# Routing the expert-selection transfers (tokens, experts, picked matrices, diagonal blocks) through the sync queue instead of the scalar queue

A Trainium2 kernel in raw Bass, reviewed for correctness before it was run.

## The reference

~~~python
import numpy as np
import jax
import jax.numpy as jnp
def _softmax(x, axis=-1):
    return jax.nn.softmax(x, axis=axis)
def _gelu(x):
    return jax.nn.gelu(x, approximate=True)
def _silu(x):
    return jax.nn.silu(x)
def _sigmoid(x):
    return jax.nn.sigmoid(x)
def _layernorm(x, axis=-1, eps=1e-05):
    m = jnp.mean(x, axis=axis, keepdims=True)
    v = jnp.var(x, axis=axis, keepdims=True)
    return (x - m) / jnp.sqrt(v + eps)
def _scatter_add(tgt, idx, src, axis=0):
    return tgt.at[idx].add(src)
def _segment_sum(src, seg, n):
    return jax.ops.segment_sum(src, seg, n)
kernel_name = 'mk_cond_resid_d2_seqx_r8_1b612b'
def setup_inputs(seed: int=0):
    np.random.seed(seed)
    _w = jnp.asarray
    def _rec_inputs():
        import jax
        import jax.numpy as jnp
        _rk = jax.random.key(seed)
        x = -0.000125 + 0.9999 * jax.random.normal(jax.random.fold_in(_rk, 1), (64, 32, 512), jnp.float32)
        _lenS = 32 - jax.random.randint(jax.random.fold_in(_rk, 7), (64,), 0, max(1, 32 // 4) + 1, jnp.int32)
        _lenS2 = 32 - jax.random.randint(jax.random.fold_in(_rk, 8), (64,), 0, max(1, 32 // 4) + 1, jnp.int32)
        condB_codebook = -0.0625 + 0.715345 * jax.random.normal(jax.random.fold_in(_rk, 11), (64,), jnp.float32)
        itok_B_0_15 = jax.random.randint(jax.random.fold_in(_rk, 12), (64,), 0, 16, jnp.int32)
        return (x, condB_codebook, itok_B_0_15)
    x, condB_codebook, itok_B_0_15 = _rec_inputs()
    def _L0_cond_setup():
        import jax, jax.numpy as jnp
        import numpy as np
        GROUP = 128
        LORA_ALPHA = 32.0
        LORA_RANK = 64
        key = jax.random.key(seed)
        k1, k2, k3, k4 = jax.random.split(key, 4)
        O, I = (512, 512)
        x = jax.random.normal(k1, (4, 256, I), dtype=jnp.float32)
        weight = jax.random.normal(k2, (O, I), dtype=jnp.float32) * 0.02
        wg = weight.reshape(O, I // GROUP, GROUP)
        scale_log = jnp.log(jnp.clip(jnp.max(jnp.abs(wg), axis=2, keepdims=True), 1e-05))
        codebook = jnp.array([-1.0, -0.25, 0.0, 1.0], dtype=jnp.float32)
        lora_A = jax.random.normal(k3, (LORA_RANK, I), dtype=jnp.float32) * 0.02
        lora_B = jax.random.normal(k4, (O, LORA_RANK), dtype=jnp.float32) * 0.02
        return {'x': x, 'weight': weight, 'scale_log': scale_log, 'codebook': codebook, 'lora_A': lora_A, 'lora_B': lora_B}
    _L0_cond_all = _L0_cond_setup()
    _L0_cond_in = {k: v for k, v in _L0_cond_all.items() if k in ('weight', 'scale_log', 'lora_A', 'lora_B')}
    del _L0_cond_all
    def _L1_cond_setup():
        import jax, jax.numpy as jnp
        import numpy as np
        B, C, T = (64, 32, 512)
        S, D = (16, 32)
        key = jax.random.key(seed)
        k1, k2, k3 = jax.random.split(key, 3)
        x = jax.random.normal(k1, (B, C, T), dtype=jnp.float32)
        condition = jax.random.randint(k2, (B,), 0, S, dtype=jnp.int64)
        bound = float(np.sqrt(6.0 / C))
        weights = jax.random.uniform(k3, (S, C, D), dtype=jnp.float32, minval=-bound, maxval=bound)
        return {'x': x, 'condition': condition, 'weights': weights}
    _L1_cond_all = _L1_cond_setup()
    _L1_cond_in = {k: v for k, v in _L1_cond_all.items() if k in ('weights',)}
    del _L1_cond_all
    return {'x': x, 'condB_codebook': condB_codebook, 'itok_B_0_15': itok_B_0_15, 'L0_cond_weight': _L0_cond_in['weight'], 'L0_cond_scale_log': _L0_cond_in['scale_log'], 'L0_cond_lora_A': _L0_cond_in['lora_A'], 'L0_cond_lora_B': _L0_cond_in['lora_B'], 'L1_cond_weights': _L1_cond_in['weights']}
def reference(x, condB_codebook, itok_B_0_15, L0_cond_weight, L0_cond_scale_log, L0_cond_lora_A, L0_cond_lora_B, L1_cond_weights):
    import jax
    import jax.numpy as jnp
    def _L0_cond_ref(x, weight, scale_log, codebook, lora_A, lora_B):
        import jax, jax.numpy as jnp
        import numpy as np
        GROUP = 128
        LORA_ALPHA = 32.0
        LORA_RANK = 64
        O, I = weight.shape
        lora_delta = lora_B @ lora_A * (LORA_ALPHA / LORA_RANK)
        cb = codebook / jnp.clip(jnp.max(jnp.abs(codebook)), 1e-08)
        scale = jnp.exp(scale_log)
        wg = (weight + lora_delta).reshape(O, I // GROUP, GROUP)
        normalized = wg / scale
        thresholds = (cb[:-1] + cb[1:]) * 0.5
        idx = jnp.searchsorted(thresholds, normalized, side='left')
        quantized = cb[idx]
        w = jax.lax.stop_gradient(quantized - normalized) + normalized
        w_q = (w * scale).reshape(O, I)
        w_eff = w_q + lora_delta
        return x @ w_eff.T
    def _L1_cond_ref(x, condition, weights):
        import jax, jax.numpy as jnp
        import numpy as np
        B, C, T = (64, 32, 512)
        S, D = (16, 32)
        W = weights[condition]
        return jnp.einsum('bct,bcd->bdt', x, W)
    x = x + _L0_cond_ref(x, L0_cond_weight, L0_cond_scale_log, condB_codebook, L0_cond_lora_A, L0_cond_lora_B)
    x = x + _L1_cond_ref(x, itok_B_0_15, L1_cond_weights)
    return x
_drawn_inputs = setup_inputs
def setup_inputs(seed=0):
    import zlib
    import numpy as np
    out = dict(_drawn_inputs(seed))
    spreads = {}
    factors = {}
    for name, (base, spread) in spreads.items():
        noise = np.random.default_rng([zlib.crc32(name.encode()), seed]).standard_normal(out[name].shape)
        drawn = base * np.exp(spread * noise) if base else spread * noise
        out[name] = jnp.asarray(drawn.astype(out[name].dtype))
    for name, factor in factors.items():
        out[name] = (out[name] * factor).astype(out[name].dtype)
    return out
~~~

## The kernel before

This version passed the check below.

~~~python
from contextlib import ExitStack
import concourse.bass as bass
from concourse import mybir
ALU = mybir.AluOpType
ACT = mybir.ActivationFunctionType
F32 = mybir.dt.float32
F32R = mybir.dt.float32r
I32 = mybir.dt.int32
AX_X = mybir.AxisListType.X
P = 128
BIG = 1.5e38
SLOTS = 8
LORA_SCALE = 32.0 / 64.0
LOG2E = 1.4426950408889634
LN2_HI = 0.693359375
LN2_LO = -2.12194440e-4
ROUND = 1.5 * 2.0 ** 23 + 127.0
EXP_COEFFS = [1 / 5040.0, 1 / 720.0, 1 / 120.0, 1 / 24.0, 1 / 6.0, 0.5, 1.0]
def build(nc, x, codebook, tokens, weight, scale_log, lora_a, lora_b, experts, out):
    B, C, T = x.shape
    O, I = weight.shape
    R = lora_a.shape[0]
    L = codebook.shape[0]
    G = scale_log.shape[1]
    NE = experts.shape[0]
    PB = P // C
    RT = B * C // P
    OC = O // P
    IC = I // P
    HALVES = 2
    HO = O // HALVES
    UH = OC // HALVES
    NB_OUT = 3
    ST = 4
    LT = 2
    PE_SLOTS = (4, 0)
    EARLY_PE = 4
    EARLY = 12
    TURN_AT = (12, 14)
    DVE_TILES = ()
    assert G == IC and T == I and L == 64
    x_rows = x.rearrange("b c t -> (b c) t").rearrange("(r p) t -> p r t", p=P)
    out_rows = out.rearrange("b c t -> (b c) t").rearrange("(r p) t -> p r t", p=P)
    picked_dram = nc.dram_tensor("picked_dram", (B, C * C), F32, kind="Internal").ap()
    with ExitStack() as ctx:
        def sb(name, shape, dt=F32):
            return ctx.enter_context(nc.sbuf_tensor(name, shape, dt))
        def bank(name, shape):
            return ctx.enter_context(nc.psum_tensor(name, shape, F32))
        def sem(name):
            return ctx.enter_context(nc.semaphore(name))
        x_sb = sb("x_sb", [P, RT, T])
        w_sb = sb("w_sb", [P, OC, I])
        la_sb = sb("la_sb", [R, I])
        lb_sb = sb("lb_sb", [P, OC, R])
        slog = sb("slog", [P, OC, G])
        cb_raw = sb("cb_raw", [P, L])
        tok_sb = sb("tok_sb", [NE, B], I32)
        experts_sb = sb("experts_sb", [NE, C * C])
        expert_no = sb("expert_no", [NE, 1], I32)
        expert_f = sb("expert_f", [NE, 1])
        takes = sb("takes", [NE, B])
        picked = sb("picked", [B, C * C])
        blocks = sb("blocks", [P, RT, P])
        ident = sb("ident", [P, P])
        cb = sb("cb", [P, L])
        half_cb = sb("half_cb", [P, L])
        cbmax = sb("cbmax", [P, 2])
        tree = sb("tree", [P, L + 1])
        used = sb("used", [P, L])
        unused = sb("unused", [P, L])
        level = sb("level", [P, L])
        held = sb("held", [P, L + 1])
        step = sb("step", [P, L])
        step_up = sb("step_up", [P, L])
        key = sb("key", [P, L])
        match = sb("match", [P, SLOTS, L])
        junk = sb("junk", [P, L])
        top = sb("top", [P, SLOTS])
        top_step = sb("top_step", [P, SLOTS])
        top_hi = sb("top_hi", [P, SLOTS], F32R)
        top_lo = sb("top_lo", [P, SLOTS], F32R)
        step_diag = sb("step_diag", [P, max(PE_SLOTS), 2, P], F32R)
        base = sb("base", [P, 1])
        count = sb("count", [P, 1])
        count_i = sb("count_i", [P, 1], I32)
        warm_sb = sb("warm_sb", [P, 1])
        NSC = OC * G
        e_x = sb("e_x", [P, NSC])
        e_t = sb("e_t", [P, NSC])
        e_k = sb("e_k", [P, NSC])
        e_r = sb("e_r", [P, NSC])
        e_2k = sb("e_2k", [P, NSC])
        e_p = sb("e_p", [P, 2, NSC])
        scale = sb("scale", [P, OC, G])
        rscale = sb("rscale", [P, OC, G])
        scale_diag = sb("scale_diag", [P, OC, G, P])
        HI = UH * I
        lbt = sb("lbt", [R, O])
        norm = sb("norm", [P, HI])
        passed = sb("passed", [P, max(PE_SLOTS), HI], F32R)
        jump = sb("jump", [P, 4, HI])
        acc = sb("acc", [P, HI])
        diff = acc
        quant = w_sb
        m_hi = sb("m_hi", [P, IC, O], F32R)
        m_lo = sb("m_lo", [P, IC, O], F32R)
        z_hi = sb("z_hi", [P, RT, IC, P], F32R)
        z_lo = sb("z_lo", [P, RT, IC, P], F32R)
        z_sb = x_sb
        out_sb = x_sb
        delta_ps = bank("delta_ps", [P, UH, I])
        turn_ps = bank("turn_ps", [P, IC, P])
        z_ps = [bank(f"z_ps{i}", [P, IC, P]) for i in range(2)]
        out_ps = bank("out_ps", [P, NB_OUT, 512])
        picked_ps = out_ps[0:B, 0:2]
        lora_in = sem("lora_in")
        slog_in = sem("slog_in")
        cb_in = sem("cb_in")
        tok_in = sem("tok_in")
        w_in = [sem(f"w_in{u}") for u in range(OC)]
        XD = RT // LT
        x_in = [sem(f"x_in{i}") for i in range(XD)]
        experts_in = sem("experts_in")
        takes_ready = sem("takes_ready")
        experts_ready = sem("experts_ready")
        blocks_clear = sem("blocks_clear")
        picked_ready = sem("picked_ready")
        pool_step = sem("pool_step")
        ident_ready = sem("ident_ready")
        blocks_ready = sem("blocks_ready")
        lbt_turned = sem("lbt_turned")
        lbt_ready = sem("lbt_ready")
        delta_ready = sem("delta_ready")
        delta_used = sem("delta_used")
        picked_copied = sem("picked_copied")
        picked_out = sem("picked_out")
        scale_ready = sem("scale_ready")
        scale_diag_ready = sem("scale_diag_ready")
        steps_split = sem("steps_split")
        step_diag_ready = sem("step_diag_ready")
        passed_ready = sem("passed_ready")
        steps_summed = sem("steps_summed")
        sum_used = sem("sum_used")
        quant_ready = sem("quant_ready")
        warm = sem("warm")
        z_copied = sem("z_copied")
        turned = sem("turned")
        m_hi_ready = sem("m_hi_ready")
        m_lo_ready = sem("m_lo_ready")
        z_ready = sem("z_ready")
        z_hi_ready = sem("z_hi_ready")
        z_lo_ready = sem("z_lo_ready")
        z_lo_dve = sem("z_lo_dve")
        out_ready = sem("out_ready")
        out_copied = sem("out_copied")
        stored = sem("stored")
        dve_step = sem("dve_step")
        search_step = sem("search_step")
        block = ctx.enter_context(nc.Block())
        @block.sync
        def _(sp):
            sp.dma_start(slog[:], scale_log.rearrange("(u p) g one -> p u (g one)", p=P)).then_inc(slog_in, 16)
            sp.dma_start(lb_sb[:], lora_b.rearrange("(u p) r -> p u r", p=P)).then_inc(lora_in, 16)
            sp.dma_start(la_sb[:], lora_a).then_inc(lora_in, 16)
            def load_w(u):
                sp.dma_start(w_sb[:, u], weight[u * P:(u + 1) * P]).then_inc(w_in[u], 16)
            def load_x(i):
                rows = slice(i * LT, (i + 1) * LT)
                sp.dma_start(x_sb[:, rows], x_rows[:, rows]).then_inc(x_in[i], 16)
            load_w(0)
            load_w(1)
            for i in range(XD):
                load_x(i)
                if i == XD // 2:
                    load_w(2)
                    load_w(3)
            for n in range(HALVES * RT // ST):
                h, r = n // (RT // ST), n % (RT // ST) * ST
                sp.wait_ge(out_copied, (n + 1) * ST)
                sp.dma_start(out_rows[:, r:r + ST, h * HO:(h + 1) * HO],
                             out_sb[:, r:r + ST, h * HO:(h + 1) * HO]).then_inc(stored, 16)
            sp.wait_ge(stored, 16 * (HALVES * RT // ST))
        @block.gpsimd
        def _(pool):
            nc.gpsimd.memset(ident[:], 0.0).then_inc(pool_step, 1)
            pool.wait_ge(pool_step, 1)
            nc.gpsimd.affine_select(out=ident[:], in_=ident[:], compare_op=ALU.not_equal, fill=1.0, base=0,
                                    pattern=[[-1, P]], channel_multiplier=1).then_inc(ident_ready, 1)
            nc.gpsimd.iota(expert_no[:], [[0, 1]], base=0, channel_multiplier=1).then_inc(pool_step, 1)
            pool.wait_ge(pool_step, 2)
            nc.gpsimd.tensor_copy(expert_f[:], expert_no[:]).then_inc(pool_step, 1)
            pool.wait_ge(pool_step, 3)
            pool.wait_ge(tok_in, 16)
            nc.gpsimd.tensor_scalar(takes[:], tok_sb[:], expert_f[:, 0:1], None, ALU.is_equal).then_inc(takes_ready, 1)
            pool.wait_ge(experts_in, 16)
            diagonal = experts_sb[:, 0:C * C:C + 1]
            nc.gpsimd.tensor_scalar(diagonal, diagonal, 1.0, None, ALU.add).then_inc(experts_ready, 1)
            nc.gpsimd.memset(blocks[:], 0.0).then_inc(blocks_clear, 1)
            pool.wait_ge(scale_ready, 1)
            for u in range(OC):
                for g in range(G):
                    nc.gpsimd.tensor_scalar(scale_diag[:, u, g], ident[:], scale[:, u, g:g + 1], None,
                                            ALU.mult).then_inc(scale_diag_ready, 1)
            for r in range(RT):
                if r not in DVE_TILES:
                    pool.wait_ge(z_copied, r + 1)
                    flat = z_hi[:, r].rearrange("p i n -> p (i n)")
                    nc.gpsimd.tensor_tensor(z_lo[:, r].rearrange("p i n -> p (i n)"), z_sb[:, r],
                                            flat.bitcast(F32), ALU.subtract).then_inc(z_lo_ready, 1)
        @block.scalar
        def _(act):
            act.dma_start(cb_raw[:], codebook.rearrange("(o l) -> o l", o=1).broadcast_to([P, L])
                          ).then_inc(cb_in, 16)
            act.dma_start(tok_sb[:], tokens.rearrange("(o b) -> o b", o=1).broadcast_to([NE, B])).then_inc(tok_in, 16)
            act.dma_start(experts_sb[:], experts.rearrange("e c d -> e (c d)")).then_inc(experts_in, 16)
            act.wait_ge(ident_ready, 1)
            nc.scalar.activation(warm_sb[:], ident[:, 0:1], ACT.Copy).then_inc(warm, 1)
            act.wait_ge(lbt_turned, 1)
            nc.scalar.activation(lbt[:], turn_ps[0:R].rearrange("p a b -> p (a b)"), ACT.Copy,
                                 scale=LORA_SCALE).then_inc(lbt_ready, 1)
            act.wait_ge(picked_ready, 1)
            nc.scalar.activation(picked[:], picked_ps.rearrange("b k n -> b (k n)"), ACT.Copy).then_inc(picked_copied, 1)
            act.wait_ge(picked_copied, 1)
            act.wait_ge(blocks_clear, 1)
            act.dma_start(picked_dram, picked[:]).then_inc(picked_out, 16)
            act.wait_ge(picked_out, 16)
            for q in range(PB):
                act.dma_start(blocks[q * C:(q + 1) * C, :, q * C:(q + 1) * C],
                              picked_dram.rearrange("(r q) (c d) -> q c r d", q=PB, c=C)[q]
                              ).then_inc(blocks_ready, 16)
            act.wait_ge(steps_split, 2)
            for s in range(max(PE_SLOTS)):
                for part, top_part in enumerate((top_hi, top_lo)):
                    nc.scalar.activation(step_diag[:, s, part], ident[:], ACT.Copy,
                                         scale=top_part[:, s:s + 1].bitcast(F32)).then_inc(step_diag_ready, 1)
            def high_z(r):
                act.wait_ge(z_ready, r + 1)
                nc.scalar.activation(z_hi[:, r], z_ps[r % 2][:], ACT.Copy).then_inc(z_hi_ready, 1)
                nc.scalar.activation(z_sb[:, r], z_ps[r % 2][:].rearrange("p i n -> p (i n)"), ACT.Copy
                                     ).then_inc(z_copied, 1)
            def high_m(u):
                act.wait_ge(turned, u + 1)
                nc.scalar.activation(m_hi[:, :, u * P:(u + 1) * P], turn_ps[:], ACT.Copy).then_inc(m_hi_ready, 1)
            def copy_out(n):
                h, r = n // RT, n % RT
                act.wait_ge(out_ready, n + 1)
                nc.scalar.activation(out_sb[:, r, h * HO:(h + 1) * HO], out_ps[:, n % NB_OUT, 0:HO],
                                     ACT.Copy).then_inc(out_copied, 1)
            for r in range(EARLY):
                high_z(r)
            high_m(0)
            high_m(1)
            for r in range(RT):
                if r + EARLY < RT:
                    high_z(r + EARLY)
                copy_out(r)
                if r == TURN_AT[0]:
                    high_m(2)
                if r == TURN_AT[1]:
                    high_m(3)
            for n in range(RT, 2 * RT):
                copy_out(n)
        @block.tensor
        def _(pe):
            pe.wait_ge(ident_ready, 1)
            pe.wait_ge(lora_in, 32)
            for u in range(OC):
                last = nc.tensor.transpose(turn_ps[0:R, u, :], lb_sb[:, u, :], ident[:])
            last.then_inc(lbt_turned, 1)
            def delta(u):
                if u == 0:
                    pe.wait_ge(lbt_ready, 1)
                if u == UH:
                    pe.wait_ge(sum_used, 1)
                nc.tensor.matmul(delta_ps[:, u % UH], lbt[:, u * P:(u + 1) * P], la_sb[:], start=True,
                                 stop=True).then_inc(delta_ready, 1)
            def sum_steps():
                pe.wait_ge(delta_used, 1)
                for s in range(PE_SLOTS[0]):
                    pe.wait_ge(step_diag_ready, 2 * (s + 1))
                    pe.wait_ge(passed_ready, s + 1)
                    for part in range(2):
                        for v in range(UH):
                            last = nc.tensor.matmul(delta_ps[:, v], step_diag[:, s, part],
                                                    passed[:, s, v * I:(v + 1) * I],
                                                    start=(s == 0 and part == 0),
                                                    stop=(s == PE_SLOTS[0] - 1 and part == 1))
                last.then_inc(steps_summed, 1)
            def make_z(r):
                pe.wait_ge(x_in[r // (RT // XD)], 16)
                if r == 0:
                    pe.wait_ge(blocks_ready, 16 * PB)
                if r >= 2:
                    pe.wait_ge(z_copied, r - 1)
                for i in range(IC):
                    last = nc.tensor.matmul(z_ps[r % 2][:][:, i, :], x_sb[:, r, i * P:(i + 1) * P], blocks[:, r, :],
                                            start=True, stop=True)
                last.then_inc(z_ready, 1)
            def turn(u):
                pe.wait_ge(quant_ready, u // UH + 1)
                if u == 0:
                    pe.wait_ge(scale_diag_ready, OC * G)
                if u >= 1:
                    pe.wait_ge(m_lo_ready, u)
                own = slice(u * P, (u + 1) * P)
                for i in range(IC):
                    chunk = slice(i * P, (i + 1) * P)
                    nc.tensor.matmul(turn_ps[:, i, :], quant[:, u, chunk], scale_diag[:, u, i], start=True, stop=False)
                    if i == u:
                        nc.tensor.matmul(turn_ps[:, i, :], ident[:], ident[:], start=False, stop=False)
                    last = nc.tensor.matmul(turn_ps[:, i, :], la_sb[:, chunk], lbt[:, own], start=False, stop=True)
                last.then_inc(turned, 1)
            def product(n):
                h, r = n // RT, n % RT
                if r == 0:
                    pe.wait_ge(m_hi_ready, (h + 1) * UH)
                    pe.wait_ge(m_lo_ready, (h + 1) * UH)
                if h == 0:
                    pe.wait_ge(z_hi_ready, r + 1)
                    if r in DVE_TILES:
                        pe.wait_ge(z_lo_dve, sum(t <= r for t in DVE_TILES))
                    else:
                        pe.wait_ge(z_lo_ready, sum(t not in DVE_TILES for t in range(r + 1)))
                if n >= NB_OUT:
                    pe.wait_ge(out_copied, n - NB_OUT + 1)
                dst = out_ps[:, n % NB_OUT, 0:HO]
                cols = slice(h * HO, (h + 1) * HO)
                k = 0
                for i in range(IC):
                    for zz, mm in ((z_lo, m_hi), (z_hi, m_lo), (z_hi, m_hi)):
                        last = nc.tensor.matmul(dst, zz[:, r, i, :], mm[:, i, cols], start=(k == 0),
                                                stop=(k == 3 * IC - 1))
                        k += 1
                last.then_inc(out_ready, 1)
            pe.wait_ge(takes_ready, 1)
            pe.wait_ge(experts_ready, 1)
            for k in range(2):
                last = nc.tensor.matmul(picked_ps[:, k], takes[:], experts_sb[:, k * 512:(k + 1) * 512],
                                        start=True, stop=True)
            last.then_inc(picked_ready, 1)
            delta(0)
            delta(1)
            for r in range(EARLY_PE):
                make_z(r)
            sum_steps()
            for r in range(EARLY_PE, EARLY):
                make_z(r)
            delta(2)
            delta(3)
            turn(0)
            turn(1)
            for r in range(RT):
                if r + EARLY < RT:
                    make_z(r + EARLY)
                product(r)
                if r == TURN_AT[0]:
                    turn(2)
                if r == TURN_AT[1]:
                    turn(3)
            for n in range(RT, 2 * RT):
                product(n)
        @block.vector
        def _(dve):
            done = [0]
            def run(ins):
                done[0] += 1
                ins.then_inc(dve_step, 1)
                return done[0]
            def need(n):
                dve.wait_ge(dve_step, n)
            V = nc.vector
            dve.wait_ge(slog_in, 16)
            s_in = slog[:].rearrange("p u g -> p (u g)")
            a = run(V.tensor_scalar(e_x[:], s_in, -87.0, 88.0, ALU.max, ALU.min))
            dve.wait_ge(cb_in, 16)
            b = run(V.tensor_reduce(cbmax[:, 0:1], cb_raw[:], AX_X, ALU.max, apply_absolute_value=True))
            need(a)
            a = run(V.tensor_scalar(e_t[:], e_x[:], LOG2E, ROUND, ALU.mult, ALU.add))
            need(b)
            b = run(V.tensor_scalar(cbmax[:, 1:2], cbmax[:, 0:1], 1e-8, None, ALU.max))
            need(a)
            a = run(V.tensor_scalar(e_k[:], e_t[:], ROUND, None, ALU.subtract))
            need(b)
            b = run(V.reciprocal(cbmax[:, 0:1], cbmax[:, 1:2]))
            need(a)
            a = run(V.scalar_tensor_tensor(e_r[:], e_k[:], -LN2_HI, e_x[:], ALU.mult, ALU.add))
            need(b)
            b = run(V.tensor_scalar(cb[:], cb_raw[:], cbmax[:, 0:1], None, ALU.mult))
            need(a)
            a = run(V.scalar_tensor_tensor(e_r[:], e_k[:], -LN2_LO, e_r[:], ALU.mult, ALU.add))
            need(b)
            b = run(V.tensor_scalar(half_cb[:], cb[:], 0.5, None, ALU.mult))
            run(V.tensor_scalar(e_2k[:].bitcast(I32), e_t[:].bitcast(I32), 23, None, ALU.logical_shift_left))
            run(V.memset(tree[:, 0:1], -BIG))
            run(V.memset(tree[:, L:L + 1], BIG))
            run(V.memset(held[:, 0:1], 0.0))
            need(b)
            b = run(V.tensor_tensor(tree[:, 1:L], half_cb[:, 0:L - 1], half_cb[:, 1:L], ALU.add))
            need(a)
            a = run(V.tensor_scalar(e_p[:, 0], e_r[:], EXP_COEFFS[0], None, ALU.mult))
            n_exp = 1
            s = L // 4
            while s >= 1:
                nodes, low, high = tree[:, s:L:2 * s], tree[:, 0:L:2 * s], tree[:, 2 * s:L + 1:2 * s]
                need(b)
                b = run(V.tensor_tensor(nodes, nodes, low, ALU.max))
                need(a)
                a = run(V.scalar_tensor_tensor(e_p[:, n_exp % 2], e_p[:, (n_exp - 1) % 2], EXP_COEFFS[n_exp],
                                               e_r[:], ALU.add, ALU.mult))
                n_exp += 1
                need(b)
                b = run(V.tensor_tensor(nodes, nodes, high, ALU.min))
                s //= 2
            while n_exp < len(EXP_COEFFS):
                need(a)
                a = run(V.scalar_tensor_tensor(e_p[:, n_exp % 2], e_p[:, (n_exp - 1) % 2], EXP_COEFFS[n_exp],
                                               e_r[:], ALU.add, ALU.mult))
                n_exp += 1
            need(b)
            b = run(V.tensor_tensor(used[:], tree[:, 0:L], tree[:, 1:L + 1], ALU.is_lt))
            need(a)
            scale_flat = scale[:].rearrange("p u g -> p (u g)")
            a = run(V.scalar_tensor_tensor(scale_flat, e_p[:, (n_exp - 1) % 2], 1.0, e_2k[:], ALU.add, ALU.mult))
            need(b)
            b = run(V.tensor_scalar(unused[:], used[:], -1.0, 1.0, ALU.mult, ALU.add))
            b2 = run(V.tensor_tensor(level[:], used[:], cb[:], ALU.mult))
            k1 = run(V.tensor_scalar(key[:], used[:], 2 * BIG, -BIG, ALU.mult, ALU.add))
            need(a)
            a = run(V.reciprocal(rscale[:].rearrange("p u g -> p (u g)"), scale_flat))
            dve.sem_inc(scale_ready, 1)
            need(b2)
            b = run(V.tensor_tensor_scan(held[:, 1:L + 1], unused[:], level[:], 0.0, ALU.mult, ALU.add))
            need(k1)
            k1 = run(V.tensor_tensor(key[:], key[:], tree[:, 0:L], ALU.min))
            need(b)
            b = run(V.tensor_tensor(step[:], held[:, 1:L + 1], held[:, 0:L], ALU.subtract))
            need(k1)
            k1 = run(V.max(top[:], key[:]))
            need(b)
            b = run(V.scalar_tensor_tensor(step_up[:], tree[:, 0:L], -BIG, step[:], ALU.is_gt, ALU.mult))
            need(k1)
            k1 = run(V.tensor_tensor(
                match[:], top[:].rearrange("p (s o) -> p s o", o=1).broadcast_to([P, SLOTS, L]),
                key[:].rearrange("p (o l) -> p o l", o=1).broadcast_to([P, SLOTS, L]), ALU.is_equal))
            run(V.scalar_tensor_tensor(junk[:], tree[:, 0:L], -BIG, step[:], ALU.is_equal, ALU.mult,
                                       accum_out=base[:]))
            c = run(V.tensor_reduce(count[:], used[:], AX_X, ALU.add))
            need(k1)
            k1 = run(V.tensor_tensor(
                match[:], match[:], step_up[:].rearrange("p (o l) -> p o l", o=1).broadcast_to([P, SLOTS, L]),
                ALU.mult))
            need(c)
            c = run(V.tensor_copy(count_i[:], count[:]))
            need(k1)
            slots_known = run(V.tensor_reduce(top_step[:], match[:], AX_X, ALU.add))
            need(slots_known)
            n = run(V.tensor_copy(top_hi[:], top_step[:]))
            need(n)
            V.tensor_tensor(top_lo[:], top_step[:], top_hi[:].bitcast(F32), ALU.subtract).then_inc(steps_split, 2)
            need(c)
            n_used = dve.value_load(count_i[0:1, 0:1], min_val=1, max_val=L)
            def quantize(h):
                units = slice(h * UH, (h + 1) * UH)
                for u in range(h * UH, (h + 1) * UH):
                    dve.wait_ge(w_in[u], 16)
                dve.wait_ge(delta_ready, (h + 1) * UH)
                w_flat = w_sb[:, units].rearrange("p u i -> p (u i)")
                n = run(V.tensor_tensor(w_flat, w_flat, delta_ps[:].rearrange("p u i -> p (u i)"), ALU.add))
                need(n)
                n = run(V.tensor_tensor(
                    norm[:].rearrange("p (k i) -> p k i", i=I // G), w_flat.rearrange("p (k i) -> p k i", i=I // G),
                    rscale[:, units].rearrange("p u (g o) -> p (u g) o", o=1).broadcast_to([P, UH * G, I // G]),
                    ALU.mult))
                if h == 0:
                    dve.sem_inc(delta_used, 1)
                need(n)
                for s in range(PE_SLOTS[h]):
                    V.tensor_scalar(passed[:, s], norm[:], top[:, s:s + 1], None, ALU.is_gt).then_inc(passed_ready, 1)
                mine = range(PE_SLOTS[h], SLOTS)
                added = {}
                def step_over(s):
                    if s - 4 in added:
                        need(added[s - 4])
                    return run(V.tensor_scalar(jump[:, s % 4], norm[:], top[:, s:s + 1], top_step[:, s:s + 1],
                                               ALU.is_gt, ALU.mult))
                j = {s: step_over(s) for s in mine[0:3]}
                need(j[mine[1]])
                a = run(V.scalar_tensor_tensor(acc[:], jump[:, mine[0] % 4], base[:, 0:1], jump[:, mine[1] % 4],
                                               ALU.add, ALU.add))
                added[mine[0]] = added[mine[1]] = a
                for s in mine[2:]:
                    if s + 1 in mine:
                        j[s + 1] = step_over(s + 1)
                    need(max(j[s], a))
                    a = added[s] = run(V.tensor_tensor(acc[:], acc[:], jump[:, s % 4], ALU.add))
                if PE_SLOTS[h]:
                    need(a)
                    dve.wait_ge(steps_summed, 1)
                    a = run(V.tensor_tensor(acc[:], acc[:], delta_ps[:].rearrange("p u i -> p (u i)"), ALU.add))
                need(a)
                if PE_SLOTS[h]:
                    dve.sem_inc(sum_used, 1)
                with dve.If(n_used > SLOTS + 1):
                    first = h * (2 * L + 1)
                    V.memset(acc[:], 0.0).then_inc(search_step, 1)
                    with dve.Fori(0, L) as k:
                        V.tensor_scalar(jump[:, 0], norm[:], tree[:, bass.ds(k, 1)], step[:, bass.ds(k, 1)],
                                        ALU.is_gt, ALU.mult).then_inc(search_step, 1)
                        dve.wait_ge(search_step, k * 2 + (first + 2))
                        V.tensor_tensor(acc[:], acc[:], jump[:, 0], ALU.add).then_inc(search_step, 1)
                        dve.wait_ge(search_step, k * 2 + (first + 3))
                n = run(V.tensor_tensor(diff[:], acc[:], norm[:], ALU.subtract))
                need(n)
                V.tensor_tensor(quant[:, units].rearrange("p u i -> p (u i)"), diff[:], norm[:],
                                ALU.add).then_inc(quant_ready, 1)
            def low_m(u):
                dve.wait_ge(m_hi_ready, u + 1)
                cols = slice(u * P, (u + 1) * P)
                V.tensor_tensor(m_lo[:, :, cols], turn_ps[:], m_hi[:, :, cols].bitcast(F32),
                                ALU.subtract).then_inc(m_lo_ready, 1)
            def low_z(r):
                dve.wait_ge(z_copied, r + 1)
                V.tensor_tensor(z_lo[:, r].rearrange("p i n -> p (i n)"), z_sb[:, r],
                                z_hi[:, r].rearrange("p i n -> p (i n)").bitcast(F32),
                                ALU.subtract).then_inc(z_lo_dve, 1)
            quantize(0)
            low_m(0)
            low_m(1)
            quantize(1)
            low_m(2)
            low_m(3)
INPUTS = ["x", "condB_codebook", "itok_B_0_15", "L0_cond_weight", "L0_cond_scale_log", "L0_cond_lora_A",
          "L0_cond_lora_B", "L1_cond_weights"]
def kernel(**inputs):
    import numpy as np
    import concourse.bacc as bacc
    from concourse.bass_utils import run_bass_kernel_spmd
    nc = bacc.Bacc("TRN2", target_bir_lowering=False, num_devices=1)
    arrays, args = {}, []
    for name in INPUTS:
        a = np.ascontiguousarray(inputs[name])
        arrays[f"in_{name}"] = a
        args.append(nc.dram_tensor(f"in_{name}", a.shape, mybir.dt.from_np(a.dtype), kind="ExternalInput").ap())
    shape = inputs["x"].shape
    args.append(nc.dram_tensor("out_0", shape, F32, kind="ExternalOutput").ap())
    build(nc, *args)
    r = run_bass_kernel_spmd(nc, [arrays], core_ids=[0])
    return r.results[0]["out_0"]
~~~

## The change

The change takes the token and expert loads, the store of the picked matrices to DRAM and the four block reloads off the scalar engine's instruction stream and issues them from the sync engine. The token and expert loads now come first in that stream. The DRAM round trip is woven around the second x load, so the scalar engine no longer stalls on DMA completions and can go on to the step diagonals and the z copies. The remaining x and weight loads follow the block loads.

~~~diff
--- before.py
+++ after.py
@@ -159,8 +159,10 @@
         search_step = sem("search_step")
         block = ctx.enter_context(nc.Block())
         @block.sync
         def _(sp):
+            sp.dma_start(tok_sb[:], tokens.rearrange("(o b) -> o b", o=1).broadcast_to([NE, B])).then_inc(tok_in, 16)
+            sp.dma_start(experts_sb[:], experts.rearrange("e c d -> e (c d)")).then_inc(experts_in, 16)
             sp.dma_start(slog[:], scale_log.rearrange("(u p) g one -> p u (g one)", p=P)).then_inc(slog_in, 16)
             sp.dma_start(lb_sb[:], lora_b.rearrange("(u p) r -> p u r", p=P)).then_inc(lora_in, 16)
             sp.dma_start(la_sb[:], lora_a).then_inc(lora_in, 16)
             def load_w(u):
@@ -169,9 +171,19 @@
                 rows = slice(i * LT, (i + 1) * LT)
                 sp.dma_start(x_sb[:, rows], x_rows[:, rows]).then_inc(x_in[i], 16)
             load_w(0)
             load_w(1)
-            for i in range(XD):
+            load_x(0)
+            sp.wait_ge(picked_copied, 1)
+            sp.dma_start(picked_dram, picked[:]).then_inc(picked_out, 16)
+            load_x(1)
+            sp.wait_ge(picked_out, 16)
+            sp.wait_ge(blocks_clear, 1)
+            for q in range(PB):
+                sp.dma_start(blocks[q * C:(q + 1) * C, :, q * C:(q + 1) * C],
+                             picked_dram.rearrange("(r q) (c d) -> q c r d", q=PB, c=C)[q]
+                             ).then_inc(blocks_ready, 16)
+            for i in range(2, XD):
                 load_x(i)
                 if i == XD // 2:
                     load_w(2)
                     load_w(3)
@@ -211,25 +223,15 @@
         @block.scalar
         def _(act):
             act.dma_start(cb_raw[:], codebook.rearrange("(o l) -> o l", o=1).broadcast_to([P, L])
                           ).then_inc(cb_in, 16)
-            act.dma_start(tok_sb[:], tokens.rearrange("(o b) -> o b", o=1).broadcast_to([NE, B])).then_inc(tok_in, 16)
-            act.dma_start(experts_sb[:], experts.rearrange("e c d -> e (c d)")).then_inc(experts_in, 16)
             act.wait_ge(ident_ready, 1)
             nc.scalar.activation(warm_sb[:], ident[:, 0:1], ACT.Copy).then_inc(warm, 1)
             act.wait_ge(lbt_turned, 1)
             nc.scalar.activation(lbt[:], turn_ps[0:R].rearrange("p a b -> p (a b)"), ACT.Copy,
                                  scale=LORA_SCALE).then_inc(lbt_ready, 1)
             act.wait_ge(picked_ready, 1)
             nc.scalar.activation(picked[:], picked_ps.rearrange("b k n -> b (k n)"), ACT.Copy).then_inc(picked_copied, 1)
-            act.wait_ge(picked_copied, 1)
-            act.wait_ge(blocks_clear, 1)
-            act.dma_start(picked_dram, picked[:]).then_inc(picked_out, 16)
-            act.wait_ge(picked_out, 16)
-            for q in range(PB):
-                act.dma_start(blocks[q * C:(q + 1) * C, :, q * C:(q + 1) * C],
-                              picked_dram.rearrange("(r q) (c d) -> q c r d", q=PB, c=C)[q]
-                              ).then_inc(blocks_ready, 16)
             act.wait_ge(steps_split, 2)
             for s in range(max(PE_SLOTS)):
                 for part, top_part in enumerate((top_hi, top_lo)):
                     nc.scalar.activation(step_diag[:, s, part], ident[:], ACT.Copy,
~~~

## The check

The check is the build for the chip, then a run in the instruction-level simulator with its race detector on. The run must end, and the outputs must be finite and agree with the reference within bounds. The ways it can end:

A. it passes
B. a data race: two accesses to the same memory (SBUF, PSUM or DRAM) that nothing orders, a PSUM bank conflict among them
C. a semaphore race: a wait that different increments can meet, or an increment or clear that is not ordered with a wait and can change what the wait sees
D. deadlock or hang: instructions wait on each other for ever, whether the build finds the cycle, the simulator stops, or the run times out
E. NaN or inf turns up in an output or on the way
F. wrong values: finite, but they differ from the reference by more than the check allows
G. a read of memory that was never written or still holds another tile's data, or an access out of bounds
H. the build refuses the kernel: no space, an operand or instruction that the hardware rules do not allow, or a check of the builder such as low-precision accumulation
I. the chip stops the program with an error

## The review, before the run

**Deadlock on the sync stream (main new risk).** Sync now stops at `sp.wait_ge(picked_copied, 1)` with x loads 1..7 and w 2..3 not yet issued.
- `picked_copied` comes from ScalarE, after `ident_ready`, `lbt_turned` and `picked_ready`.
- `lbt_turned` needs `ident_ready` and `lora_in` 32. Both lora loads are issued before the wait.
- `picked_ready` needs `takes_ready` and `experts_ready`. GpSimd raises these after `tok_in` and `experts_in`, whose DMAs are now the first two on sync.
- On TensorE the picked matmuls precede `delta(0)` and every `make_z`, so nothing in the chain needs x, w or blocks.
- `blocks_clear` follows `experts_ready` on GpSimd and comes before its `scale_ready` wait.

No cycle exists.

**Later streams.** ScalarE next waits for `steps_split`, which VectorE reaches from `slog_in` and `cb_in` alone. The `slog` load precedes the new waits on sync, and `cb_raw` stays on ScalarE. `quantize(0)` needs w 0 and 1, also issued before the waits. `quantize(1)` needs w 2 and 3, issued later by a stream that by then waits on nothing further.

**Load coverage.** RT = 64*32/128 = 16, LT = 2, XD = 8. `load_x(0)`, `load_x(1)` and `range(2, XD)` issue each index once. `XD // 2` = 4 lies in that range, so w 2 and 3 are still loaded.

**`picked`.** ScalarE writes it, and the sync DMA reads it after `picked_copied`. Nothing rewrites it, so dropping ScalarE's own wait exposes no reader.

**`picked_dram`.** The store increments `picked_out` by 16. Sync waits for the full 16 before issuing any of the four reads. `load_x(1)` in between has its own semaphore, `x_in[1]`, and cannot fill that count.

**`blocks`.** The GpSimd memset is ordered by `sp.wait_ge(blocks_clear, 1)` before the four DMA writes. The writes go to disjoint partitions, q*32 to q*32+31. TensorE waits for `16 * PB` = 64, the total of all four, so no partial sum can satisfy it.

**PSUM reuse, the place deserving the least trust.** `picked_ps` is banks 0 and 1 of `out_ps`, and `product(0)` and `product(1)` overwrite them with no `out_copied` wait. ScalarE's read of `picked_ps` must come first. The old order ran through ScalarE's self-wait and its block DMAs. Now it runs `picked_copied` → sync wait → block DMAs → `blocks_ready` 64 → TensorE in `make_z(0)`, well before any product. The edge is preserved.

**Other hazards that might have leaned on ScalarE's old waits.**
- `ident`, read for `step_diag`, is covered by the direct `ident_ready` wait.
- `turn_ps` reuse after the `lbt` read is covered by `lbt_ready` in `delta(0)`.
- In-place `z_sb = x_sb`: x load → `x_in` → TensorE → `z_ready` → ScalarE write, unchanged.
- `copy_out` over `z_sb`: GpSimd's read → `z_lo_ready` → `product` → `out_ready`, unchanged.
- `z_ps` reuse still goes through `z_copied >= r - 1`; `out_ps` still goes through `out_copied`.

**Semaphores.** `tok_in`, `experts_in` and `picked_out` have one DMA each and waits of 16. `picked_copied` and `blocks_clear` have one increment each, with the wait moved to sync. No increment is duplicated or left on both engines.

**DMA legality.** These are plain non-casting copies, which either hardware-DGE queue accepts; the Trainium skill's page "DMA: Bandwidth & Descriptors" ties casts and accumulation to GpSimd. Shapes are the ones already used. Each block load has 32*16 = 512 runs of 128 bytes, far below the per-engine descriptor limit.

**Values.** No arithmetic, layout or dtype changes, and every buffer is still written before it is read.

A 95%, B 2%, C 0.5%, D 1.5%, E 0.2%, F 0.3%, G 0.2%, H 0.2%, I 0.1%.

Forecast: A

## The result

The version passed the check.

## Which parts matter

Each of these was run through the same check:

- the change without its part at lines 163 to 163 (from `sp.dma_start(slog[:], scale_log.rearrange("(u p) g one -> p u (g one)"`) of the kernel before: deadlocked ("DeadlockException: Deadlock detected! / simulate(): machine quiescent with 31 timeline(s) still parked — deadlock: /   core 0 I-1036: parked on SemWait { wait: SyncWait { sync_type: semaphore, id: 126, ant_name: Some("delta_ready"), wait_mode: sem_ge_imm, wait_value: Some(2), wait_reg: None }, receive_overhead_ns: 7 }")
- the change without its part at lines 173 to 173 (from `for i in range(XD):`) of the kernel before: deadlocked ("DeadlockException: Deadlock detected! / simulate(): machine quiescent with 62 timeline(s) still parked — deadlock: /   core 0 I-1051: parked on SemWait { wait: SyncWait { sync_type: semaphore, id: 135, ant_name: Some("steps_summed"), wait_mode: sem_ge_imm, wait_value: Some(1), wait_reg: None }, receive_overhead_ns: 7 }")
- the change without its part at lines 224 to 231 (from `act.wait_ge(picked_copied, 1)`) of the kernel before: failed with a data race ("RaceCondition: Single-core race (core 0) / WRITE(picked_dram) without proper synchronization with prior op WRITE(picked_dram) that updates picked_out to 16, but this WRITE only waited on picked_out >= 0. Both are SDMA packets (numbered per (queue, engine) ring, over the whole run, in the order their producers registered them): prior is packets on HWDGE queue of SP (qSPDynamicHW) engines 0,1,2,3,4,5,6,7,8,9,10,11,12,13,14,15 (#8 on engine 0); current is packets on HWDGE queue of Activation (qActDynamicHW) engines 0,1,2,3,4,5,6,7,8,9,10,11,12,13,14,15 (#1 ")

## Why

The change moves seven transfers to another issuing engine without altering addresses, shapes or semaphore totals. It holds because each order that the moved transfers need is now a semaphore wait on sync, and sync's new waits need nothing issued behind them.

**The wait on `picked_copied`.** In code order, sync first issues the token, expert, `slog`, `lb_sb`, `la_sb`, w 0, w 1 and x 0 loads. Then it stops at `sp.wait_ge(picked_copied, 1)`.
- ScalarE raises that semaphore after waiting on `ident_ready`, `lbt_turned` and `picked_ready`.
- TensorE needs `lora_in` 32 for the transposes, then `takes_ready` and `experts_ready` for the picked matmuls. All of this precedes its first `make_z`.
- GpSimd needs `tok_in` and `experts_in`.

Every DMA in that chain is already issued. Had the `la_sb` load stood below the wait, ScalarE would wait for `lbt_turned`, TensorE for `lora_in`, and sync for ScalarE: a cycle (not run).

**Token and expert loads.** Without line 163's part no engine issues them. GpSimd stops at `pool.wait_ge(tok_in, 16)`, so `takes_ready` never rises. TensorE's wait on it stands before `delta(0)`. VectorE's `dve.wait_ge(delta_ready, (h + 1) * UH)`, 2 on the first call, is the parked wait in the message. The steps between are read from the code; the message names only that one wait.

**Block loads.** Without line 173's part nobody stores `picked_dram` or raises `blocks_ready`. TensorE reaches `pe.wait_ge(blocks_ready, 16 * PB)`, 64, in `make_z(0)`, which stands before `sum_steps()`. VectorE waits in `quantize(0)` on `steps_summed`, the wait the message prints. With the part present, four DMAs of 16 give exactly 64.

**One owner of `picked_dram`.** Keeping ScalarE's lines 224 to 231 made both queues store it. The detector reported the Activation write against the SP write, because it "only waited on picked_out >= 0". The removal is therefore as necessary as the addition. In the passing version there is one store, `sp.wait_ge(picked_out, 16)` follows it, and the four reads come after that wait. `load_x(1)` in between counts on `x_in[1]` alone.

**`blocks`.** GpSimd's memset comes after `experts_ready`, so the picked chain does not order it before the block DMAs. Only `sp.wait_ge(blocks_clear, 1)` does. Omitting that line should give a race between the memset and the loads (not run).

**PSUM banks.** `picked_ps = out_ps[0:B, 0:2]` shares its banks with products 0 and 1, which have no `out_copied` wait. ScalarE's read is ordered before them through `picked_copied`, sync's DMAs, `blocks_ready` and TensorE's later program order. The path is as complete as before, with sync in ScalarE's place.

**Not settled.** No run leaves out the part that removes the two loads from ScalarE. No run measures whether the new placement is faster.

## On a chip

The pass does not show the speed: the block loads now follow w 0, w 1, x 0 and x 1 on the sync queue, where before they had ScalarE's own queue. The Trainium skill's page "DMA: Bandwidth & Descriptors" says both queues feed the same 16 engines, which take turns between queue rows, so the delay before `make_z(0)` has to be measured on a chip.

## The review in hindsight

The forecast was right. The deciding step was tracing what raises `picked_copied` back to its DMAs and concluding that "nothing in the chain needs x, w or blocks". That closed the main new way to hang, since sync now blocks in the middle of its loads.

The line "No increment is duplicated or left on both engines" also agrees with the code. The left-out runs show why it matters: a missing issuer of the token and expert loads or of the block loads deadlocked, and a second issuer of `picked_dram` raced.

The PSUM paragraph followed the shared banks of `picked_ps` and `out_ps` through the moved DMAs instead of assuming that the old order survived. No real flaw is visible in the argument.

## What to carry to other kernels

When a transfer moves from one engine's stream to another, check that exactly one engine issues it: here none gave a deadlock far from the missing line, and two gave a write race in DRAM. Place each new blocking wait in its stream, trace what raises the semaphore, and confirm that every DMA of that chain that the same stream issues stands above the wait. Replace each order that the old engine's program order gave and that is still needed with a semaphore wait, and wait for the full count, through all the DMAs that can be in flight together on that semaphore, since by the Trainium skill's page "DMA: Bandwidth & Descriptors" a lower value does not tell which bytes have landed.
